# A change to a kernel

A Trainium2 kernel in raw Bass. Each change is traced through the code before it is run; then its result is given, and at the end why.

## The inputs

From the reference program:

~~~python
kernel_name = 'mk_adaln_d1_jaxref_r8_a712e2'
~~~

The reference program's inputs, by name, type and shape:

~~~text
L0_attn_x: float32 [2, 1024, 128]
L0_attn_W_dkv: float32 [128, 32]
L0_attn_W_uk: float32 [32, 512]
L0_attn_W_uv: float32 [32, 512]
L0_attn_W_dq: float32 [128, 64]
L0_attn_W_uq: float32 [64, 512]
L0_attn_W_qr: float32 [64, 256]
L0_attn_W_kr: float32 [128, 32]
L0_attn_W_out: float32 [512, 128]
L0_attn_idx_wq: float32 [128, 256]
L0_attn_idx_wk: float32 [128, 64]
L0_attn_idx_w: float32 [4]
L0_attn_raw_delta: float32 [16]
L0_ffn_wqkv: float32 [2, 128, 1536]
L0_ffn_q_scale: float32 [2, 64]
L0_ffn_k_scale: float32 [2, 64]
L0_ffn_wo: float32 [2, 512, 128]
L0_ffn_ln_g: float32 [2, 128]
L0_ffn_ln_b: float32 [2, 128]
L0_ffn_w1: float32 [2, 128, 682]
L0_ffn_b1: float32 [2, 682]
L0_ffn_w2: float32 [2, 341, 128]
L0_ffn_b2: float32 [2, 128]
L0_c: float32 [2, 128]
L0_wmod: float32 [128, 768]
~~~

## The kernel

This version passes the check below. Parts that the changes do not touch are left out, as marked.

~~~python
from contextlib import ExitStack
import numpy as np
import concourse.bass as bass
from concourse import mybir
ALU = mybir.AluOpType
ACT = mybir.ActivationFunctionType
AX_X = mybir.AxisListType.X
F32 = mybir.dt.float32
F16 = mybir.dt.float16
BF16 = mybir.dt.bfloat16
U16 = mybir.dt.uint16
P = 128
B, L, D = 2, 1024, 128
TILES = L // P
CKV, CQ, H, DH, ROPE = 32, 64, 8, 64, 32
# ... lines 16 to 21 left out
PAIRS = L // PAIR
# ... lines 23 to 26 left out
ATTN_SCALE = float(DH + ROPE) ** -0.5
# ... lines 28 to 30 left out
QK_SCALE = 8.0
LN_EPS = 1e-5
NEG = -1e30
NEGMAX = -3e38
# ... lines 35 to 93 left out
def kernel_program(nc, ins, consts, out):
# ... lines 95 to 97 left out
    with ExitStack() as top:
        top.enter_context(nc.allow_non_contiguous_dma(reason="vectors of at most 256 elements, one per partition"))
        def sb(name, shape, dt=F32, ctx=top):
            return ctx.enter_context(nc.sbuf_tensor(name, list(shape), dt))
# ... lines 102 to 116 left out
class Attention:
    def __init__(self, nc, ctx, ins, consts, sb_, ident, ones, mod, x1T, idx_d, c_d):
        def sb(name, shape, dt=F32):
            return sb_(name, shape, dt, ctx)
# ... lines 121 to 127 left out
        self.feat = sb("feat", [P, B * TILES, 3, 64], BF16)
# ... lines 129 to 138 left out
def setup_block(nc, a, x_d):
    ins, consts = a.ins, a.consts
    wqkv, wo, w1, w2, fvec = a.ffn
    with ExitStack() as ctx:
        def sb(name, shape, dt=F32):
            return ctx.enter_context(nc.sbuf_tensor(name, list(shape), dt))
        def sem(name):
            return ctx.enter_context(nc.semaphore(name))
# ... lines 147 to 202 left out
        block = ctx.enter_context(nc.Block())
        @block.sync
        def _(sp):
            sp.dma_start(x[:], x_d.rearrange("b (n p) d -> p (b n) d", p=P)).then_inc(x_loaded, 16)
            def w(dst, src):
                sp.dma_start(dst, src).then_inc(w_loaded, 16)
# ... lines 209 to 225 left out
            qr = ins["L0_attn_W_qr"].rearrange("k (h d) -> k h d", h=H)
            w(a.WQ[:, :, 64:96], qr)
            w(a.WQ[:, :, 96:112], qr[:, :, HALF:ROPE])
            w(a.WQ[:, :, 112:128], qr[:, :, 0:HALF])
# ... lines 230 to 234 left out
            sp.wait_ge(ft_c, 1)
            sp.dma_start(a.c_d.rearrange("(n p) c -> p n c", p=P), F[:, :, 0:CKV]).then_inc(rows_stored, 16)
            sp.wait_ge(rows_stored, 16)
        @block.gpsimd
        def _(pool):
# ... lines 240 to 271 left out
        @block.tensor
        def _(pe):
# ... lines 274 to 322 left out
        @block.scalar
        def _(act):
            act.wait_ge(w_loaded, 16 * N_W)
            act.activation(ce[:], cT[:], ACT.Exp, scale=-1.0).then_inc(c_exp, 1)
            act.wait_ge(c_loaded, 16 * N_C_POOL)
            act.activation(d1[:], dl[:], ACT.Exp, scale=-1.0).then_inc(d_exp, 1)
# ... lines 329 to 335 left out
            for q in range(8):
# ... lines 337 to 341 left out
                if q < 4:
                    act.activation(hT[:, sl], banks[q % 4][:], ACT.Identity, scale=a.mod[:, 1, b:b + 1],
                                   bias=a.mod[:, 0, b:b + 1]).then_inc(turn_copied, 1)
                else:
                    act.copy(xT[:, sl], banks[q % 4][:]).then_inc(turn_copied, 1)
            for q in range(4):
# ... lines 348 to 352 left out
                act.activation(kex[64:128, sl], kab[64:128, sl], ACT.Exp, scale=-1.0).then_inc(kv_exp, 1)
                act.wait_ge(kv_exp, q + 1)
                act.activation(kab[64:128, sl], kex[64:128, sl], ACT.Ln, bias=1.0).then_inc(kv_ln, 1)
# ... lines 356 to 361 left out
            act.activation(fex[:], fab[:], ACT.Exp, scale=-1.0).then_inc(ft_exp, 1)
            act.wait_ge(ft_exp, 1)
            act.activation(fab[:], fex[:], ACT.Ln, bias=1.0).then_inc(ft_ln, 1)
# ... lines 365 to 375 left out
        @block.vector
        def _(dve):
# ... lines 378 to 392 left out
            dve.tensor_tensor(cs[:], cT[:], ce[:], ALU.mult).then_inc(c_silu, 1)
# ... lines 394 to 398 left out
            dve.tensor_scalar(arg[:, 0, :], sg[:], PI, None, ALU.mult)
            dve.tensor_scalar(arg[:, 1, :], sg[:], -PI, PI / 2, ALU.mult, ALU.add).then_inc(d_step, 1)
            dve.wait_ge(rstd_ready, 1)
            for n in range(B * TILES):
                dve.tensor_scalar(xn[:, n, :], x[:, n, :], mv[:, n, 0:1], rstd[:, n:n + 1],
                                  ALU.subtract, ALU.mult).then_inc(normed, 1)
# ... lines 405 to 410 left out
            for k, o in enumerate((2, 5)):
                dve.tensor_scalar(gsg[:, k, :], a.mod[:, o, :], 0.0, 2.0, ALU.is_ge, ALU.mult)
                dve.scalar_tensor_tensor(out=gab[:, k, :], in0=a.mod[:, o, :], scalar=-1.0, in1=a.mod[:, o, :],
                                         op0=ALU.mult, op1=ALU.max).then_inc(mod_gate, 1)
# ... lines 415 to 417 left out
            for k, o in enumerate((2, 5)):
                last = dve.scalar_tensor_tensor(out=a.mod[:, o, :], in0=gsg[:, k, :], scalar=-1.0, in1=gab[:, k, :],
                                                op0=ALU.add, op1=ALU.mult)
            last.then_inc(mod_ready, 1)
            dve.wait_ge(d_sin, 1)
            dve.scalar_tensor_tensor(out=sind[:], in0=sn[:, 0, :], scalar=-2.0, in1=sn[:, 1, :],
                                     op0=ALU.mult, op1=ALU.mult)
            dve.scalar_tensor_tensor(out=d1[:], in0=sn[:, 0, :], scalar=-2.0, in1=sn[:, 0, :],
                                     op0=ALU.mult, op1=ALU.mult).then_inc(tab_step, 1)
# ... lines 427 to 429 left out
            for k in range(2):
                dve.tensor_scalar(a.tabs[64:128, k, :], ropet[64:128, 2 * k, :], cosd[64:128, 32:33], None,
                                  ALU.mult).then_inc(tab_step, 1)
            dve.tensor_tensor(rtmp[:], rankt[:, 0:4:2, :], cosd[:, 0:32].unsqueeze(1).broadcast_to([P, 2, ROPE]), ALU.mult)
            dve.tensor_tensor(a.rankCS[:], rankt[:, 1:4:2, :], sind[:, 0:32].unsqueeze(1).broadcast_to([P, 2, ROPE]),
                              ALU.mult).then_inc(tab_step, 1)
            dve.wait_ge(tab_step, 5)
            for k in range(2):
                dve.scalar_tensor_tensor(out=a.tabs[64:128, k, :], in0=ropet[64:128, 2 * k + 1, :],
                                         scalar=sind[64:128, 32:33], in1=a.tabs[64:128, k, :],
                                         op0=ALU.mult, op1=ALU.add)
# ... lines 441 to 449 left out
            for q in range(4):
# ... lines 451 to 456 left out
                dve.tensor_tensor(kh[64:128, sl], kex[64:128, sl], a.tabs[64:128, 0, p0:p0 + 512], ALU.mult).then_inc(kv_rot, 1)
# ... lines 458 to 464 left out
            dve.tensor_copy(a.feat[:, :, 0, :], F[:]).then_inc(ft_split, 1)
            dve.wait_ge(ft_split, 1)
            dve.tensor_tensor(F2[:], F[:], a.feat[:, :, 0, :], ALU.subtract).then_inc(ft_split, 1)
            dve.wait_ge(ft_split, 2)
            dve.tensor_copy(a.feat[:, :, 1, :], F2[:]).then_inc(ft_split, 1)
            dve.wait_ge(ft_split, 3)
            dve.tensor_tensor(a.feat[:, :, 2, :], F2[:], a.feat[:, :, 1, :], ALU.subtract).then_inc(ft_split, 1)
N_C_POOL = 1 + 7 + 7
class Tally:
    def __init__(self, sem, per, credit=0, before=0):
        self.sem, self.per, self.credit, self.before = sem, per, credit, before
    def wait(self, eng, b, n):
        assert n + self.credit > 0
        eng.wait_ge(self.sem, b * self.per + (n + self.credit + self.before * self.per))
# ... lines 479 to 507 left out
def attention_block(nc, a):
    use = misc_plan()
    assert len(use) % 2 == 0
    pick_ops = {i: 3 * len(key_blocks(i)) + 1 + 3 * TOP_ROUNDS - 1 + (3 if i == 0 else 1) for i in range(TILES)}
    with ExitStack() as ctx:
        def sb(name, shape, dt=F32):
            return ctx.enter_context(nc.sbuf_tensor(name, list(shape), dt))
        def tally(name, per, credit=0):
            return Tally(ctx.enter_context(nc.semaphore(name)), per, credit)
        qi = sb("qi", [P, IDX_HEADS, P])
        relu = sb("relu", [P, 2, 512])
        isum = sb("isum", [P, L])
        vals = sb("vals", [P, 8])
        idx16 = sb("idx16", [P, NSEL], U16)
# ... lines 522 to 530 stand in the diff
        QA = sb("QA", [P, 2, P * H])
        G = sb("G", [P, 4, GROUPS, 64])
        gA = sb("gA", [P, GROUPS, ROPE])
        gB = sb("gB", [P, GROUPS, ROPE])
        GT = sb("GT", [P, GROUPS // 2, P])
        Sm = sb("Sm", [P, 2, SCOLS])
        nmx = sb("nmx", [P, 2, 2])
        Z = sb("Z", [P, 2, 2])
        rz = sb("rz", [P, 2, 2])
        Pb = sb("Pb", [P, 2, 2, 256])
        PTb = sb("PTb", [P, 2, 256])
        cw = sb("cw", [WIN, 4, 2, CKV])
        OT = sb("OT", [CKV, 2, P * H])
        psG = [ctx.enter_context(nc.psum_tensor(f"psG{i}", [P, GROUPS, 64], F32)) for i in range(2)]
# ... lines 545 to 556 left out
        gathered = tally("gathered", PAIRS, 2)
# ... lines 558 to 573 left out
        q_exp = tally("q_exp", 2 * TILES)
        q_ln = tally("q_ln", 2 * TILES)
        q_pass = tally("q_pass", 2 * TILES)
        q_turn = tally("q_turn", 2 * TILES)
# ... lines 578 to 590 left out
        block = ctx.enter_context(nc.Block())
        @block.sync
        def _(sp):
            with sp.Fori(0, B) as b:
                def windows(m):
                    pv_done.wait(sp, b, m - 3)
                    for k in range(2):
                        w0 = 0 if m < 2 else PAIR * m + UNIT * k - LW
                        sp.dma_start(cw[:, m % 4, k, :], a.c_d[bass.ds(b * L + w0, WIN), :]).then_inc(cw_loaded[m % 4].sem, 16)
                def spread(i):
                    picking.wait(sp, b, first_pick[i + 1])
                    sp.dma_start(a.idx_d[b * TILES + i], idxh[:, i % 2, :]).then_inc(idx_stored.sem, 16)
                    idx_stored.wait(sp, b, 16 * (i + 1))
                    oh_ready.wait(sp, b, PPT * (i - 1))
                    sp.dma_start(idxb[:, i % 2, :], a.idx_d[b * TILES + i].rearrange("t j -> (t j)").partition_broadcast(P)
                                 ).then_inc(idx_spread.sem, 16)
                spread(0)
                for m in range(PAIRS):
                    windows(m)
                    if m % PPT == 2 and m // PPT + 1 < TILES:
                        spread(m // PPT + 1)
        @block.gpsimd
        def _(pool):
            for t in (m_free[0], m_free[1], idx_stored, oh_ready, gathered, g_copied, g_rot, gt_copied,
                      s_ready, s_read, p_exp, pt_ready, pt_copied, pv_done, o_copied):
                pool.sem_inc(t.sem, t.credit)
            CC = a.rankCS[:, 0:1, :].broadcast_to([P, GROUPS, ROPE])
            SS = a.rankCS[:, 1:2, :].broadcast_to([P, GROUPS, ROPE])
            with pool.Fori(0, B) as b:
                for m in range(PAIRS):
                    g = G[:, m % 4]
                    g_copied.wait(pool, b, m + 1)
                    g_rot.wait(pool, b, m)
                    pool.tensor_tensor(gA[:], g[:, :, CKV:64], CC, ALU.mult)
                    pool.tensor_tensor(gB[:, :, 0:HALF], g[:, :, CKV + HALF:64], SS[:, :, 0:HALF], ALU.mult)
                    pool.tensor_tensor(gB[:, :, HALF:ROPE], g[:, :, CKV:CKV + HALF], SS[:, :, HALF:ROPE],
                                       ALU.mult).then_inc(g_step.sem, 1)
                    g_step.wait(pool, b, m + 1)
                    pool.tensor_tensor(g[:, :, CKV:64], gA[:], gB[:], ALU.add).then_inc(g_rot.sem, 1)
        @block.tensor
        def _(pe):
            pe.wait_ge(cleared, 1)
            with pe.Fori(0, B) as b:
# ... lines 634 to 656 left out
                def halves(i):
                    for x in range(2):
                        M = bank(("half", i, x))
                        q_turn.wait(pe, b, 2 * i + 2)
                        pe.matmul(M[:], a.selm[:, 1, :], QW[:, x * 512:(x + 1) * 512],
                                  start=True, stop=True).then_inc(m_ready.sem, 1)
                def attn_out(i):
                    M = bank(("attn", i))
                    o_copied.wait(pe, b, PPT * (i + 1))
                    for h in range(H):
                        mm = pe.matmul(M[:, 0:P], a.Wvo[:, h, :], OT[:, i % 2, h:P * H:H],
                                       start=(h == 0), stop=(h == H - 1))
                    mm.then_inc(m_ready.sem, 1)
                def gather(m):
                    oh_ready.wait(pe, b, m + 1)
                    g_copied.wait(pe, b, m - 1)
                    nch = m // PPT + 1
                    for g in range(GROUPS):
# ... lines 675 to 681 stand in the diff
                    g_rot.wait(pe, b, m + 1)
                    gt_copied.wait(pe, b, m)
                    o_copied.wait(pe, b, m - 1)
                    for n in range(GROUPS // 2):
                        mm = pe.transpose(psT[:, n, :], G[:, m % 4, 2 * n:2 * n + 2, :].rearrange("p g f -> p (g f)"), a.ident[:])
                    mm.then_inc(t_ready.sem, 1)
                def local_scores(m):
                    i, p = m // PPT, m % PPT
                    q_pass.wait(pe, b, 2 * i + 2)
                    s_read.wait(pe, b, 2 * m)
                    for k in range(2):
                        w0 = 0 if m < 2 else PAIR * m + UNIT * k - LW
                        c0 = (2 * p + k) * P
                        pe.matmul(psS[k][:, P:SCOLS], QR[:, i % 2, c0:c0 + P], a.khT[:, b, w0:w0 + WIN],
# ... lines 696 to 752 left out
        @block.scalar
        def _(act):
            act.wait_ge(cleared, 1)
            with act.Fori(0, B) as b:
# ... lines 757 to 769 left out
                                picking.wait(act, b, relu_user[r - 2])
                            act.activation(relu[:, r % 2, 0:n], psM[k % 2][:, 0:n], ACT.Relu).then_inc(m_free[k % 2].sem, 1)
                def queries(i):
                    for x in range(2):
                        k = use[("query", i, x)]
                        n = 2 * i + x
                        m_ready.wait(act, b, k + 1)
                        s_read.wait(act, b, 2 * PPT * (i - 1))
                        q4 = psM[k % 2][0:CKV, :].rearrange("p (h t) -> p h t", h=4)
                        qr = QR[0:CKV, i % 2, :].rearrange("p (t h) -> p h t", h=H)[:, 4 * x:4 * x + 4, :]
                        act.copy(qr, q4)
                        qw = QW[0:CKV, :].rearrange("p (t h) -> p h t", h=H)[:, 4 * x:4 * x + 4, :]
                        act.copy(qw, q4)
                        if n:
# ... lines 784 to 792 stand in the diff
                        m_ready.wait(act, b, k + 1)
                        s_read.wait(act, b, 2 * PPT * (i - 1))
                        act.copy(QA[:, i % 2, x * 512:(x + 1) * 512], psM[k % 2][:]).then_inc(m_free[k % 2].sem, 1)
                def copy_rows(m):
                    gathered.wait(act, b, m + 1)
                    pv_done.wait(act, b, m - 3)
                    act.copy(G[:, m % 4], psG[m % 2][:]).then_inc(g_copied.sem, 1)
                def copy_turned(m):
                    t_ready.wait(act, b, m + 1)
                    s_ready.wait(act, b, m)
                    act.copy(GT[:], psT[:]).then_inc(gt_copied.sem, 1)
                def probs(m):
                    for k in range(2):
                        s_read.wait(act, b, 2 * m + k + 1)
                        pt_ready.wait(act, b, m - 1)
                        act.activation(Pb[:, m % 2, k, 0:SCOLS], Sm[:, k, :], ACT.Exp, scale=-1.0,
                                       bias=nmx[:, m % 2, k:k + 1], accum_out=Z[:, m % 2, k:k + 1]).then_inc(p_exp.sem, 1)
# ... lines 810 to 836 left out
        @block.vector
        def _(dve):
# ... lines 839 to 842 left out
            with dve.Fori(0, B) as b:
# ... lines 844 to 849 left out
                def index(i):
                    n_before = 3 * sum(len(key_blocks(j)) for j in range(i))
                    for kb, (o, n) in enumerate(key_blocks(i)):
                        k = use[("score", i, kb, 0)]
                        m_ready.wait(dve, b, k + 1)
                        dve.tensor_scalar(isum[:, o:o + n], psM[k % 2][:, 0:n], 0.0, a.wix[:, 0:1], ALU.max,
                                          ALU.mult).then_inc(m_free[k % 2].sem, 1)
                        released(dve, b, ("score", i, kb, 0))
                        for h in range(1, IDX_HEADS):
                            r = n_before + 3 * kb + h - 1
                            released(dve, b, ("score", i, kb, h))
                            pick(dve.scalar_tensor_tensor(out=isum[:, o:o + n], in0=relu[:, r % 2, 0:n],
                                                          scalar=a.wix[:, h:h + 1], in1=isum[:, o:o + n],
                                                          op0=ALU.mult, op1=ALU.add))
# ... lines 864 to 866 left out
                def top_round(i, r):
                    n = P * i + P - LW
                    pick(dve.max(vals[:], isum[:, 0:n]))
                    pick(dve.max_index(idx16[:, 8 * r:8 * r + 8], vals[:], isum[:, 0:n]))
                    if r < TOP_ROUNDS - 1:
                        pick(dve.match_replace(isum[:, 0:n], vals[:], isum[:, 0:n], NEGMAX))
                        return
                    idx_stored.wait(dve, b, 16 * (i - 1))
                    if i == 0:
                        pick(dve.tensor_copy(idxf[:], idx16[:]))
                        pick(dve.tensor_tensor(idxf[:], idxf[:], a.future[:, 0, :], ALU.mult))
                        pick(dve.tensor_tensor(idxh[:, i % 2, :], idxf[:], a.future[:, 1, :], ALU.add))
                    else:
                        pick(dve.tensor_copy(idxh[:, i % 2, :], idx16[:]))
                def queries(i):
                    for x in range(2):
# ... lines 883 to 889 stand in the diff
                        released(dve, b, ("query", i, x))
                        t0 = i * P
# ... lines 892 to 899 stand in the diff
                    gathered.wait(dve, b, m - 1)
                    for c in range(i + 1):
                        last = dve.tensor_scalar(oh[:, m % 2, c, :], idxb[:, i % 2, p * 1024:(p + 1) * 1024],
                                                 a.keys[:, c:c + 1], None, ALU.is_equal)
                    last.then_inc(oh_ready.sem, 1)
                def masked_max(m):
                    s_ready.wait(dve, b, m + 1)
                    p_exp.wait(dve, b, 2 * m)
                    hold(dve, dve_passed)
                    for k in range(2):
                        dve.tensor_tensor_reduce(out=Sm[:, k, :], in0=psS[k][:, 0:SCOLS], in1=a.umask[:, 0 if m < 2 else 1, :],
                                                 scale=-ATTN_SCALE, scalar=-NEGMAX, op0=ALU.add, op1=ALU.min,
                                                 accum_out=nmx[:, m % 2, k:k + 1]).then_inc(s_read.sem, 1)
                def normalize(m):
# ... lines 914 to 916 left out
                    for k in range(2):
                        dve.tensor_scalar(Pb[:, m % 2, k, 0:SCOLS], Pb[:, m % 2, k, 0:SCOLS], rz[:, m % 2, k:k + 1], None,
                                          ALU.mult).then_inc(p_ready.sem, 1)
                def copy_probs(m):
                    pt_ready.wait(dve, b, m + 1)
                    pv_done.wait(dve, b, m)
                    dve.tensor_copy(PTb[:], psPT[:]).then_inc(pt_copied.sem, 1)
                def residual(i):
                    k = use[("attn", i)]
                    m_ready.wait(dve, b, k + 1)
                    xs = a.x1T[:, b, i * P:(i + 1) * P]
                    dve.scalar_tensor_tensor(out=xs, in0=psM[k % 2][:, 0:P], scalar=a.mod[:, 2, bass.ds(b, 1)], in1=xs,
                                             op0=ALU.mult, op1=ALU.add).then_inc(m_free[k % 2].sem, 1)
                index(0)
                for r in range(TOP_ROUNDS):
# ... lines 932 to 937 stand in the diff
                    if s + 1 < PAIRS:
                        if (s + 1) % PPT:
                            onehot(s + 1)
                    if s % PPT == 3 and i + 2 < TILES:
                        index(i + 2)
                    if s % PPT == 1 and i + 1 < TILES:
                        queries(i + 1)
                    if s >= 2:
                        copy_probs(s - 2)
                    if 1 <= s <= PAIRS:
                        masked_max(s - 1)
                    if 1 <= s <= PAIRS:
                        normalize(s - 1)
# ... lines 951 to 960 left out
def stack_blocks(nc, top, ins, consts, out, ident, ones, mod, x1T, wqkv, wo, w1, w2, fvec):
    def sb(name, shape, dt=F32):
        return top.enter_context(nc.sbuf_tensor(name, list(shape), dt))
# ... lines 964 to 980 left out
def norm_block(nc, ins, consts, ones, mod, x1T, X, Y, xpos, xtab, qks, wmask, eps):
    with ExitStack() as ctx:
        def sb(name, shape, dt=F32):
            return ctx.enter_context(nc.sbuf_tensor(name, list(shape), dt))
        def sem(name):
            return ctx.enter_context(nc.semaphore(name))
# ... lines 987 to 996 left out
        block = ctx.enter_context(nc.Block())
        @block.sync
        def _(sp):
            sp.dma_start(xpos[:], consts["xpos"]).then_inc(loaded, 16)
            sp.dma_start(wmask[:], consts["wmask"]).then_inc(loaded, 16)
            for l in range(DEPTH):
                for k, name in enumerate(("L0_ffn_q_scale", "L0_ffn_k_scale")):
                    sp.dma_start(qks[:, l, k, :], ins[name][l].partition_broadcast(P)).then_inc(loaded, 16)
            sp.wait_ge(loaded, 16 * (2 + 2 * DEPTH))
        @block.tensor
        def _(pe):
            for q in range(NQ):
                pe.matmul(ps[q][:], ones[:], x1[:, q * 512:(q + 1) * 512], start=True, stop=True).then_inc(mean_done, 1)
            for q in range(NQ):
                pe.wait_ge(squared, q + 1)
                pe.matmul(ps[NQ + q][:], ones[:], sq[:, q, :], start=True, stop=True).then_inc(var_done, 1)
        @block.scalar
        def _(act):
            for q in range(NQ):
                act.wait_ge(centred, q + 1)
                act.activation(sq[:, q, :], zc[:, q, :], ACT.Square).then_inc(squared, 1)
            act.wait_ge(eps_set, 1)
            for q in range(NQ):
                act.wait_ge(var_done, q + 1)
                act.activation(rs[:, q, :], ps[NQ + q][:], ACT.Ln, bias=eps[:, 0:1]).then_inc(logged, 1)
            for q in range(NQ):
                act.wait_ge(logged, q + 1)
                act.activation(rs[:, q, :], rs[:, q, :], ACT.Exp, scale=-0.5).then_inc(rstd_done, 1)
        @block.vector
        def _(dve):
            dve.memset(eps[:], LN_EPS).then_inc(eps_set, 1)
            dve.memset(X[:, :, 0:1], 0.0)
            dve.memset(Y[:, :, 0:1], 0.0)
            for q in range(NQ):
                dve.wait_ge(mean_done, q + 1)
                dve.tensor_tensor(zc[:, q, :], x1[:, q * 512:(q + 1) * 512], ps[q][:], ALU.subtract).then_inc(centred, 1)
            dve.wait_ge(loaded, 16 * (2 + 2 * DEPTH))
            for l in range(DEPTH):
                for k in range(2):
                    dve.tensor_tensor(xtab[:, l, :, k, :], xpos[:, :, k, :],
                                      qks[:, l, k:k + 1, :].broadcast_to([P, TILES, DH]), ALU.mult)
                    for o in (0, 32):
                        dve.tensor_tensor(xtab[:, l, :, 2 + k, o:o + 32], xpos[:, :, 2 + k, o:o + 32],
                                          qks[:, l, k:k + 1, 32 - o:64 - o].broadcast_to([P, TILES, 32]), ALU.mult)
            for q in range(NQ):
                b, o = q // 2, 1 + 512 * (q % 2)
                dve.wait_ge(rstd_done, q + 1)
                dve.tensor_tensor(zc[:, q, :], zc[:, q, :], rs[:, q, :], ALU.mult).then_inc(scaled, 1)
                dve.wait_ge(scaled, q + 1)
                dve.tensor_scalar(X[:, b, o:o + 512], zc[:, q, :], mod[:, 4, b:b + 1], mod[:, 3, b:b + 1],
                                  ALU.mult, ALU.add)
def window_block(nc, l, sem, ident, X, Y, xtab, wmask, wqkv, wo):
    tag = f"_{l}"
    with ExitStack() as ctx:
        def sb(name, shape, dt=F32):
            return ctx.enter_context(nc.sbuf_tensor(name + tag, list(shape), dt))
        def tally(name, per, credit=0):
            return Tally(sem(name), per, credit, l * B)
        def psum(name, shape):
            return ctx.enter_context(nc.psum_tensor(name + tag, list(shape), F32))
# ... lines 1057 to 1071 left out
        Z = sb("Z", [P, 2, H])
# ... lines 1073 to 1096 left out
        s_ready = tally("s_ready2", n, 2)
        s_read = tally("s_read2", n * H, H)
        p_exp = tally("p_exp2", n * H, H)
        rz_ready = tally("rz_ready2", n)
        p_ready = tally("p_ready2", n)
        o_ready = tally("o_ready", n, 4)
        o_copied = tally("o_copied2", n, 1)
        cleared = sem("cleared2")
        pe_passed = sem("pe_passed2")
        dve_passed = sem("dve_passed2")
        pool_passed = sem("pool_passed2")
        v_use = {w: k for k, w in enumerate([w for s in range(n + 2) for w in
                                             ([("v", s)] if s < n else []) + ([("y", s - 2)] if s >= 2 else [])])}
# ... lines 1110 to 1118 stand in the diff
                for t in (q_ready, q_squared, q_rotated, sq_read, qk_ready, v_free, t_free, s_ready, s_read, p_exp, o_ready,
                          o_copied):
                    pool.sem_inc(t.sem, t.credit)
            pool.wait_ge(cleared, l + 1)
            with pool.Fori(0, B) as b:
                def rotate_sum(i):
                    q_rotated.wait(pool, b, i + 1)
                    pool.tensor_tensor(rA[:], rA[:], rB[:], ALU.add).then_inc(q_summed.sem, 1)
                    sq_read.wait(pool, b, i + 1)
                    pool.sem_inc(pool_passed, 1)
                    pool.tensor_scalar(sg[:], ss[:, i % 2, :], 1e-24, None, ALU.max).then_inc(ss_safe.sem, 1)
                    ss_safe.wait(pool, b, i + 1)
                    qk_ready.wait(pool, b, i - 1 if i else 0)
                    pool.tensor_tensor(rn[:, i % 2, :], sg[:], mhalf[:], ALU.pow).then_inc(rn_ready.sem, 1)
                def probs(i):
                    rz_ready.wait(pool, b, i + 1)
                    pool.tensor_tensor(Pm[:, i % 2], Pm[:, i % 2], rz[:, i % 2, :].unsqueeze(2).broadcast_to([P, H, P]),
                                       ALU.mult).then_inc(p_ready.sem, 1)
                for s in range(n + 2):
                    if s < n:
                        rotate_sum(s)
                    if 1 <= s <= n:
                        probs(s - 1)
        @block.tensor
        def _(pe):
# ... lines 1144 to 1195 left out
        @block.scalar
        def _(act):
            act.wait_ge(cleared, l + 1)
            with act.Fori(0, B) as b:
                def stage(i):
                    v_ready.wait(act, b, v_use["v", i - 2] + 1) if i >= 2 else None
                    act.copy(hs[0:64, i % 2, :], X[0:64, b, bass.ds(1 + i * P, P)])
                    act.copy(hs[64:128, i % 2, :], X[64:128, b, bass.ds(i * P, P)]).then_inc(staged.sem, 1)
# ... lines 1204 to 1218 left out
                def probs(i):
                    t_ready.wait(act, b, t_use["p", i - 2] + 1) if i >= 2 else None
                    for h in range(H):
                        s_read.wait(act, b, H * i + h + 1)
                        act.activation(Pm[:, i % 2, h, :], Sm[:, h, :], ACT.Exp, scale=-1.0, bias=nmx[:, i % 2, h:h + 1],
# ... lines 1224 to 1246 left out
        @block.vector
        def _(dve):
# ... lines 1249 to 1252 left out
            with dve.Fori(0, B) as b:
                def project(i):
                    q_ready.wait(dve, b, i + 1)
                    qk_ready.wait(dve, b, i)
                    for k in range(2):
                        q_squared.wait(dve, b, 2 * i + k + 1)
                        v = psQ[k][:].rearrange("p (h d) -> p h d", h=H)
                        dve.tensor_tensor(rA[:, k].rearrange("p (h d) -> p h d", h=H), v,
                                          xtab[:, l, i, k:k + 1, :].broadcast_to([P, H, DH]), ALU.mult)
                        o = rB[:, k].rearrange("p (h d) -> p h d", h=H)
                        for c in (0, 32):
                            last = dve.tensor_tensor(o[:, :, c:c + 32], v[:, :, 32 - c:64 - c],
                                                     xtab[:, l, i, 2 + k:3 + k, c:c + 32].broadcast_to([P, H, 32]), ALU.mult)
# ... lines 1266 to 1268 left out
                def normed(i):
# ... lines 1270 to 1273 left out
                    dve.tensor_tensor(qk[:, i % 2].rearrange("p (g d) -> p g d", d=DH), rA[:].rearrange("p k (h d) -> p (k h) d", d=DH),
                                      rn[:, i % 2, :].unsqueeze(2).broadcast_to([P, 2 * H, DH]), ALU.mult).then_inc(qk_ready.sem, 1)
# ... lines 1276 to 1279 left out
                def masked_max(i):
# ... lines 1281 to 1283 left out
                    for h in range(H):
                        dve.tensor_tensor_reduce(out=Sm[:, h, :], in0=psS[h % 2][:, h // 2, :], in1=wmask[:, min(i, 1), :],
                                                 scale=-QK_SCALE, scalar=-NEGMAX, op0=ALU.add, op1=ALU.min,
# ... lines 1287 to 1290 left out
                def residual(i):
                    v_ready.wait(dve, b, v_use["y", i] + 1)
                    dve.tensor_tensor(Y[:, b, bass.ds(1 + i * P, P)], psV[:, 0:P], X[:, b, bass.ds(1 + i * P, P)],
# ... lines 1294 to 1307 left out
def mlp_block(nc, l, sem, ones, X, Y, w1, w2, fvec, eps):
    tag = f"_m{l}"
    with ExitStack() as ctx:
        def sb(name, shape, dt=F32):
            return ctx.enter_context(nc.sbuf_tensor(name + tag, list(shape), dt))
        def tally(name, per, credit=0):
            return Tally(sem(name), per, credit, l * B)
        def psum(name):
            return ctx.enter_context(nc.psum_tensor(name + tag, [P, 512], F32))
# ... lines 1317 to 1327 left out
        psy = [psum(f"psy{q}") for q in range(2)]
        staged = tally("mlp_staged", NB)
        mean_done = tally("mlp_mean_done", NB)
        centred = tally("mlp_centred", NB)
        squared = tally("mlp_squared", NB)
        var_done = tally("mlp_var_done", NB)
        logged = tally("mlp_logged", NB)
        rstd = tally("mlp_rstd", NB)
        scaled = tally("mlp_scaled", NB)
        h_ready = tally("mlp_h_ready", NB)
        hid_ready = tally("mlp_hid_ready", 3 * NB)
        gelu = tally("mlp_gelu", 3 * NB, 2)
        gated = tally("mlp_gated", 3 * NB, 2)
# ... lines 1341 to 1349 stand in the diff
                for t in (gelu, gated, y_ready, y_read):
                    pool.sem_inc(t.sem, t.credit)
        @block.tensor
        def _(pe):
            with pe.Fori(0, B) as b:
                for q in range(NB):
                    staged.wait(pe, b, q + 1)
                    pe.matmul(stat[q][:], ones[:], hs[:, q, :], start=True, stop=True).then_inc(mean_done.sem, 1)
                for q in range(NB):
                    squared.wait(pe, b, q + 1)
                    pe.matmul(stat[q][:], ones[:], sq[:, q, :], start=True, stop=True).then_inc(var_done.sem, 1)
                for q in range(NB):
                    h_ready.wait(pe, b, q + 1)
                    for c, (o, w) in enumerate(HCH):
                        k = 3 * q + c
                        gated.wait(pe, b, k - 1)
                        pe.matmul(psg[k % 2][0:w, :], w1[:, l, HID + o:HID + o + w], hn[:, q, :], start=True, stop=True)
                        pe.matmul(psa[k % 2][0:w, :], w1[:, l, o:o + w], hn[:, q, :], start=True, stop=True
                                  ).then_inc(hid_ready.sem, 1)
                for q in range(NB):
                    y_read.wait(pe, b, q - 1)
                    for c, (o, w) in enumerate(HCH):
                        gated.wait(pe, b, 3 * q + c + 1)
                        mm = pe.matmul(psy[q][:], w2[0:w, l, c, :], u[0:w, q, c, :], start=(c == 0), stop=(c == 2))
                    mm.then_inc(y_ready.sem, 1)
        @block.scalar
        def _(act):
            with act.Fori(0, B) as b:
                for q in range(NB):
                    y_ready.wait(act, b, q - 1)
                    act.copy(hs[0:64, q, :], Y[0:64, b, bass.ds(1 + q * 512, 512)])
                    act.copy(hs[64:128, q, :], Y[64:128, b, bass.ds(q * 512, 512)]).then_inc(staged.sem, 1)
                for q in range(NB):
                    centred.wait(act, b, q + 1)
                    act.activation(sq[:, q, :], zc[:, q, :], ACT.Square).then_inc(squared.sem, 1)
                for q in range(NB):
                    var_done.wait(act, b, q + 1)
                    act.activation(rs[:, q, :], stat[q][:], ACT.Ln, bias=eps[:, 0:1]).then_inc(logged.sem, 1)
                for q in range(NB):
                    logged.wait(act, b, q + 1)
                    act.activation(rs[:, q, :], rs[:, q, :], ACT.Exp, scale=-0.5).then_inc(rstd.sem, 1)
                for k in range(3 * NB):
                    w = HCH[k % 3][1]
                    hid_ready.wait(act, b, k + 1)
                    gated.wait(act, b, k - 1)
                    act.activation(gl[0:w, k % 2, :], psg[k % 2][0:w, :], ACT.Gelu,
                                   bias=fvec[0:w, l, 6 + k % 3:7 + k % 3]).then_inc(gelu.sem, 1)
        @block.vector
        def _(dve):
            with dve.Fori(0, B) as b:
                for q in range(NB):
                    mean_done.wait(dve, b, q + 1)
                    dve.tensor_tensor(zc[:, q, :], hs[:, q, :], stat[q][:], ALU.subtract).then_inc(centred.sem, 1)
                for q in range(NB):
                    rstd.wait(dve, b, q + 1)
                    dve.tensor_tensor(zc[:, q, :], zc[:, q, :], rs[:, q, :], ALU.mult).then_inc(scaled.sem, 1)
                    scaled.wait(dve, b, q + 1)
                    dve.tensor_scalar(hn[:, q, :], zc[:, q, :], fvec[:, l, 0:1], fvec[:, l, 1:2], ALU.mult, ALU.add
                                      ).then_inc(h_ready.sem, 1)
                for k in range(3 * NB):
                    w = HCH[k % 3][1]
                    gelu.wait(dve, b, k + 1)
                    dve.scalar_tensor_tensor(out=u[0:w, k // 3, k % 3, :], in0=psa[k % 2][0:w, :],
                                             scalar=fvec[0:w, l, 3 + k % 3:4 + k % 3], in1=gl[0:w, k % 2, :],
                                             op0=ALU.add, op1=ALU.mult).then_inc(gated.sem, 1)
                for q in range(NB):
                    y_ready.wait(dve, b, q + 1)
                    dve.scalar_tensor_tensor(out=X[:, b, bass.ds(1 + q * 512, 512)], in0=psy[q][:], scalar=fvec[:, l, 2:3],
                                             in1=Y[:, b, bass.ds(1 + q * 512, 512)], op0=ALU.add, op1=ALU.add
                                             ).then_inc(y_read.sem, 1)
def final_block(nc, ident, mod, x1T, X, out):
    with ExitStack() as ctx:
# ... lines 1422 to 1425 left out
        block = ctx.enter_context(nc.Block())
        out_t = out.rearrange("b (n p) d -> p (b n) d", p=P)
        @block.sync
        def _(sp):
            for q in range(4):
                sp.wait_ge(copied, q + 1)
                sp.dma_start(out_t[:, 4 * q:4 * q + 4, :], o[:, 4 * q:4 * q + 4, :]).then_inc(stored, 16)
            sp.wait_ge(stored, 64)
        @block.vector
        def _(dve):
            for q in range(4):
                b, c = q // 2, 512 * (q % 2)
                dve.scalar_tensor_tensor(out=z[:, q * 512:(q + 1) * 512], in0=X[:, b, 1 + c:513 + c], scalar=mod[:, 5, b:b + 1],
                                         in1=x1T[:, b, c:c + 512], op0=ALU.mult, op1=ALU.add).then_inc(summed, 1)
        @block.tensor
        def _(pe):
            for q in range(4):
                pe.wait_ge(summed, q + 1)
                for n in range(4):
                    mm = pe.transpose(ps[q][:, n, :], z[:, (4 * q + n) * P:(4 * q + n + 1) * P], ident[:])
                mm.then_inc(turned, 1)
        @block.scalar
        def _(act):
            for q in range(4):
                act.wait_ge(turned, q + 1)
                act.copy(o[:, 4 * q:4 * q + 4, :], ps[q][:]).then_inc(copied, 1)
# ... lines 1452 to 1455 left out
def kernel(**inputs):
# ... lines 1457 to 1461 left out
    for name in _INS:
        a = np.ascontiguousarray(inputs[name])
        arrays[f"in_{name}"] = a
        ins[name] = nc.dram_tensor(f"in_{name}", a.shape, _mybir.dt.from_np(a.dtype), kind="ExternalInput").ap()
# ... lines 1466 to 1474 left out
~~~

## The check

Each version is built for the chip and then run in the instruction-level simulator with its race detector on. The run must end, and the outputs must be finite and agree with the reference within bounds. A version can fail by a data race, a semaphore race, a deadlock, NaN or inf, wrong values, a read of memory that it has not written, or a refusal by the build. The simulator fills memory that was never written with NaN and refuses most reads of bytes that still belong to an earlier tile.

## Change 1, to the kernel above

~~~diff
--- before.py
+++ after.py
@@ -522,9 +522,9 @@
         idxf = sb("idxf", [P, NSEL])
         idxh = sb("idxh", [P, 2, NSEL], F16)
         idxb = sb("idxb", [P, 2, P * NSEL], F16)
+        featb = sb("featb", [P, TILES, 3, 64], BF16)
         oh = sb("oh", [P, 2, TILES, PAIR * NSEL], BF16)
-        qsp = sb("qsp", [P, 2, P, H // 2])
-        qln = sb("qln", [P, 512])
+        qsp = sb("qsp", [P, P, H // 2])
         qex = sb("qex", [P, 512])
         QR = sb("QR", [P, 2, P * H])
         QW = sb("QW", [P, P * H])
@@ -675,7 +675,7 @@
                         for c in range(nch):
                             for part in range(3):
                                 mm = pe.matmul(psG[m % 2][:, slot(g), :], oh[:, m % 2, c, g * P:(g + 1) * P],
-                                               a.feat[:, b * TILES + c, part, :],
+                                               featb[:, c, part, :],
                                                start=(c == 0 and part == 0), stop=(c == nch - 1 and part == 2))
                     mm.then_inc(gathered.sem, 1)
                 def turn_keys(m):
@@ -784,9 +784,9 @@
                             released(act, b, ("query", (n - 1) // 2, (n - 1) % 2))
                         act.activation(qex[64:128, :], psM[k % 2][64:128, :], ACT.Abs).then_inc(q_abs.sem, 1)
                         q_abs.wait(act, b, n + 1)
-                        act.activation(qln[64:128, :], qex[64:128, :], ACT.Exp, scale=-1.0).then_inc(q_exp.sem, 1)
+                        act.activation(qex[64:128, :], qex[64:128, :], ACT.Exp, scale=-1.0).then_inc(q_exp.sem, 1)
                         q_exp.wait(act, b, n + 1)
-                        act.activation(qex[64:128, :], qln[64:128, :], ACT.Ln, bias=1.0).then_inc(q_ln.sem, 1)
+                        act.activation(qex[64:128, :], qex[64:128, :], ACT.Ln, bias=1.0).then_inc(q_ln.sem, 1)
                 def halves(i):
                     for x in range(2):
                         k = use[("half", i, x)]
@@ -883,7 +883,7 @@
                         k = use[("query", i, x)]
                         n = 2 * i + x
                         q_ln.wait(dve, b, n + 1)
-                        sp_th = qsp[64:128, x].rearrange("p t h -> p h t")
+                        sp_th = qsp[64:128].rearrange("p t h -> p h t")
                         dve.scalar_tensor_tensor(out=sp_th, in0=psM[k % 2][64:128, :].rearrange("p (h t) -> p h t", h=4),
                                                  scalar=0.0, in1=qex[64:128, :].rearrange("p (h t) -> p h t", h=4),
                                                  op0=ALU.max, op1=ALU.add).then_inc(m_free[k % 2].sem, 1)
@@ -892,8 +892,8 @@
                         tr = [a.tabs[64:128, j, t0:t0 + P].unsqueeze(2).broadcast_to([64, P, 4]) for j in range(2)]
                         qr = QR[64:128, i % 2, :].rearrange("p (t h) -> p t h", h=H)[:, :, 4 * x:4 * x + 4]
                         qw = QW[64:128, :].rearrange("p (t h) -> p t h", h=H)[:, :, 4 * x:4 * x + 4]
-                        dve.tensor_tensor(qr, qsp[64:128, x], tr[1], ALU.mult).then_inc(q_pass.sem, 1)
-                        dve.tensor_tensor(qw, qsp[64:128, x], tr[0], ALU.mult).then_inc(q_turn.sem, 1)
+                        dve.tensor_tensor(qr, qsp[64:128], tr[1], ALU.mult).then_inc(q_pass.sem, 1)
+                        dve.tensor_tensor(qw, qsp[64:128], tr[0], ALU.mult).then_inc(q_turn.sem, 1)
                 def onehot(m):
                     i, p = m // PPT, m % PPT
                     idx_spread.wait(dve, b, 16 * (i + 1))
@@ -932,6 +932,8 @@
                     top_round(0, r)
                 queries(0)
                 index(1)
+                gathered.wait(dve, b, 0)
+                dve.tensor_copy(featb[:], a.feat[:, bass.ds(b * TILES, TILES), :, :])
                 onehot(0)
                 for s in range(PAIRS + 2):
                     i = s // PPT
@@ -1110,9 +1112,6 @@
         t_use = {w: k for k, w in enumerate([w for s in range(n + 2) for w in
                                              ([("qk", s - 1)] if 1 <= s <= n else []) + ([("p", s - 2)] if s >= 2 else [])])}
         block = ctx.enter_context(nc.Block())
-        @block.sync
-        def _(sp):
-            pass
         @block.gpsimd
         def _(pool):
             if l == 0:
@@ -1341,9 +1340,6 @@
         y_ready = tally("mlp_y_ready", NB, 2)
         y_read = tally("mlp_y_read", NB, 2)
         block = ctx.enter_context(nc.Block())
-        @block.sync
-        def _(sp):
-            pass
         @block.gpsimd
         def _(pool):
             if l == 0:
~~~

### Trace

1. The diff, hunk by hunk.
 - SBUF: adds `featb` [P, TILES, 3, 64] BF16; `qsp` loses its leading 2; `qln` goes.
 - PE `gather`: the moving operand becomes `featb[:, c, part, :]` in place of `a.feat[:, b * TILES + c, part, :]`.
 - ACT `queries`: Exp runs in place on `qex[64:128]`, then Ln in place.
 - DVE `queries`: writes and reads one `qsp[64:128]` for both x.
 - DVE main: `gathered.wait(dve, b, 0)` and a copy of this batch's `a.feat` into `featb`, before `onehot(0)`.
 - Window and MLP blocks: the `sync` bodies holding only `pass` go.

2. Space per partition. `featb` is 8·3·64·2 = 3072 bytes. `qsp` goes from 2·128·4·4 = 4096 to 2048, and `qln` gives back 512·4 = 2048. The net is 1024 bytes less, so no space refusal follows.

3. Does `featb` hold the bytes the matmul wants? The source is `a.feat[:, bass.ds(b * TILES, TILES), :, :]`. For b=0 it covers rows 0..7, for b=1 rows 8..15 of B·TILES = 16. `featb[:, c]` is therefore old `a.feat[:, b * TILES + c]`, with c at most 15//PPT style `nch - 1`, bounded by TILES-1 = 7. Both sides are BF16, so the copy loses nothing. All three parts are written in setup by `dve.tensor_copy(a.feat[:, :, 0, :], F[:])` and its followers, in an earlier block, and PE read the same tensor before. Operands are SBUF to SBUF on VectorE, shapes [128, 8, 3, 64] both sides: legal. A dynamic slice on this engine occurs already in `a.mod[:, 2, bass.ds(b, 1)]`.

4. Is the copy finished before PE reads it? The copy has no increment. The next datapath work on DVE is `onehot(0)`, whose `last.then_inc(oh_ready.sem, 1)` PE awaits through `oh_ready.wait(pe, b, m + 1)`. The Trainium skill's PSUM page calls the VectorE queue strict FIFO, and its VectorE page says the next op does not start until the pipe empties. The increment fires on completion of an instruction behind the copy, so it covers the copy. For later tiles, `last` already covers the earlier c iterations, m=15 as well as m=0. Ordered.

5. Can the copy of b=1 overwrite `featb` under gathers of b=0? `gathered` has per = PAIRS and credit 2. At b=0 the wait value is 0 + 2 = 2, met by Pool's credit of 2. At b=1 it is PAIRS + 2, which needs the credit and every one of the PAIRS gathers of b=0. The assertion `n + self.credit > 0` sees 2. The WAR hazard is closed by this new wait, and it closes exactly at the last gather.

6. Could different increments meet this wait, or could it hang? At b=0, gather(0) needs `oh_ready` from `onehot(0)`, which DVE issues after the wait; only the credit can fill it. At b=1, gather(0) of that batch again sits behind `onehot(0)`, so the count stops at PAIRS + 2. No overshoot. For progress: DVE reaches the point having issued every one-hot of b=0 and `queries(0)` of b=1, which itself needs PE query matmuls of b=1, issued in PE order after the b=0 gathers. The wait is nearly always met on arrival. The next `gathered.wait(dve, b, m - 1)` at m=0 asks for one less and is subsumed.

7. ACT in place. Abs writes `qex[64:128]`, `q_abs.wait(act, b, n + 1)` waits for it, Exp reads and writes the same addresses, `q_exp.wait` follows, then Ln does the same and increments `q_ln`. Each RAW and WAW step has its own wait. Each element's input and output share an address and type, as in `rs` of the norm block. Is DVE still reading `qex` when the next Exp writes? DVE reads it in the scalar_tensor_tensor that increments `m_free`; before the next Abs, ACT runs `released(act, b, ("query", (n - 1) // 2, (n - 1) % 2))`, and Exp is behind Abs. For n=1 this names ("query", 0, 0), for n=15 ("query", 7, 0). The removed `qln` was touched only by these two lines in the printed code. Closed for n>0. For n=0 of b=1, the Abs line already wrote `qex` with no guard of its own and Exp only follows it, so the new write is no earlier than an existing one.

8. The single `qsp` on DVE. x=0: scalar_tensor_tensor writes, `released` waits for it through `m_free`, then two tensor_tensor read `qsp[64:128]` into `qr` and `qw`. x=1: `q_ln.wait(dve, b, n + 1)`, then the write of the same `qsp`. Does that wait cover the two readers? ACT's Ln for n=1 stands behind `m_free` of x=0, raised by the write, not by the readers. So no semaphore orders the write after the readers; the order rests on the DVE queue alone.

9. Is that enough? All three accessors are VectorE instructions on the same partitions 64 to 127. The hazard is an earlier read against a later write. The queue is strict FIFO, and the skill's VectorE page has the next op starting only once the 8-stage pipe empties; its warning that DRAIN is not a fence is about read-after-write, measured as stale results. Here the reader has consumed its inputs before the later writer starts. That page also says an op not held starts earlier, in its section on consecutive instructions, but the later instruction would still have to overtake inputs streamed ahead of it. The RAW side, write then read, keeps its `released` wait for each x. `index` also rewrites `isum` after `max_index` reads it, though `pick` is left out and may hold a wait between them. `project` in the window block does wait on `qk_ready` before rewriting `rA`, so a stricter ordering rule remains a residual risk. Across tiles the same pattern recurs with many waits between.

10. Neighbouring quadrants: `qsp`, `a.tabs`, `qex` all start at partition 64, so no two-quadrant VectorE pair arises.

11. Removed `sync` bodies held only `pass`; no wait, increment or DMA went with them. `norm_block` has no gpsimd body and `final_block` has none either, so a block without a body for one engine is already in use.

12. Weighing. The `featb` path is ordered in both directions, values are identical, ACT in place is waited step by step. The riskiest access is the x=1 write of `qsp` over x=0's readers, closed by VectorE program order rather than by a wait. The forecast is a pass, with a data race on `qsp` as the main alternative.

Verdict before the run: it passes the check (chance of passing: 80 in 100).

### Result

The version failed with a data race.

~~~text
RaceCondition: Single-core race (core 0)
WRITE(qsp) without proper synchronization with prior op READ(qsp) which is DVE instruction #123, but this WRITE is only synchronized with DVE instructions through #121.
Prior Instruction I-14266 : DVE TensorTensor out=[dt.float32@QW_set+65536:[[1024, 64], [8, 128], [1, 4]]] in=[dt.float32@qsp_set+32768:[[512, 64], [1, 512]], dt.float32@tabs_set+131072:[[2048, 64], [1, 128], [0, 4]]] op=AluOpType.mult  update:S[q_turn]++1
Current Instruction I-14272 : DVE TensorScalarPtr wait:S[q_ln]>=R[DVE_tmp_14269] out=[dt.float32@qsp_set+32768:[[512, 64], [1, 4], [4, 128]]] in=[dt.float32@psM0_set+32768:[[512, 64], [1, 512]], 0, dt.float32@qex_set+32768:[[512, 64], [1, 512]]] op0=AluOpType.max reverse0=False op1=AluOpType.add reverse1=False apply_transpose=False is_tensor_scalar_addr=False is_scalar_tensor_tensor=True is_tensor_tensor_scan=False negate_second_output=False  update:S[m_free0]++1
~~~

## Trying a fix

Step 8 found it, and step 9 wrongly accepted queue order: READ(qsp) #123, I-14266, increments `q_turn`; the WRITE, I-14272, waits on `q_ln` and is covered only through #121. The shared `qsp` needs a wait on the previous `q_turn`, just before the write.

~~~diff
--- before.py
+++ after.py
@@ -884,4 +884,6 @@
                         n = 2 * i + x
                         q_ln.wait(dve, b, n + 1)
+                        if n:
+                            q_turn.wait(dve, b, n)
                         sp_th = qsp[64:128].rearrange("p t h -> p h t")
                         dve.scalar_tensor_tensor(out=sp_th, in0=psM[k % 2][64:128, :].rearrange("p (h t) -> p h t", h=4),
~~~

`q_turn` rises once per n, on the later reader, so waiting for n covers both reads before the rewrite. The increment comes earlier on VectorE, so no deadlock follows; the next one follows the wait. At n=0 of b=1, `index(0)` waits on PE work, which likely follows `halves(7)` and its `q_turn` wait. A hidden second fault remains possible, in `featb` or the blocks without `sync` bodies, but a pass is likely. Chance of passing: 90 in 100.

The patched version passed the check.

The run confirms that `q_turn.wait(dve, b, n)` clears the reported race and that no other fault shows; the patched version was not run on a chip. The patch cures the fault and keeps every hunk. The forecast's n=0, b=1 order rests on left-out PE lines, marked likely. No hunk was tested alone.

## Why change 1 failed

The deciding rule behind the message: on VectorE too, an overwrite needs a wait or an explicit drain that covers the earlier read; queue order does not count. Before the change, `qsp[64:128, x]` gave x=1 its own slot, and reuse a tile later was likely covered through `halves`. Chip harm is not shown by this run: the stale data that the Trainium skill's VectorE page reports comes from a read after a write, and this is a write after a read.

The trace in hindsight. Step 8 found the exact pair. Step 9 then closed it by asserting that "the reader has consumed its inputs before the later writer starts". That was taken from strict FIFO and the DRAIN text, although the same VectorE page says a next op that is not held starts earlier, and no line showed that the checker accepts queue order. The step's own exhibit pointed the other way: in `project`, DVE waits on `qk_ready`, raised by its own `normed` read of `rA`, before rewriting `rA`. Its other exhibit, `isum`, rested on the left-out `pick`, so it supported nothing.

Step 4 leans on the same pipe-empties reading, though there `oh_ready` supplies a semaphore after the copy, and the patched version kept that path and passed. Step 7 closed its n=0, b=1 case by pointing at an existing Abs write; the printed waits ahead of that write are `m_ready.wait(act, b, k + 1)` and `s_read.wait(act, b, 2 * PPT * (i - 1))`, which the step did not trace. Its words "no guard of its own" are too strong: if the left-out `per` of `s_read` is 2 * PAIRS, the second wait at b=1 needs `masked_max(27)` of b=0, which VectorE issues after `queries(7)` has read `qex`.

Step 3 gave the bound loosely with "15//PPT": `QR` has P*H = 1024 columns for `c0 = (2 * p + k) * P` and the code tests `s % PPT == 3`, so PPT is 4 and, with TILES = 8, the last m is 31; its bound of 7 still holds. Step 12 repeated step 9's error and ranked the race only second.

To carry over. When a change makes a buffer be reused sooner, as by merging two alternating slots into one, check that a semaphore path, direct or through other engines, or an explicit drain orders the next write after every reader of the old contents, even when reader and writer share VectorE; a wait that reaches only the previous write is not enough for this checker.
